# A change to a kernel

A Trainium2 kernel in Tile. Each change is traced through the code before it is run; then its result is given, and at the end why.

## The inputs

The reference program's inputs, by name, type and shape:

~~~text
L0_attn_x: float32 [4, 512, 128]
L0_attn_w_down_q: float32 [64, 128]
L0_attn_w_down_kv: float32 [64, 128]
L0_attn_w_up_q: float32 [1024, 64]
L0_attn_w_up_k: float32 [1024, 64]
L0_attn_w_up_v: float32 [1024, 64]
L0_attn_w_out: float32 [128, 1024]
L0_attn_ln_scale: float32 [128]
L0_attn_ln_bias: float32 [128]
L0_ffn_gate_w: float32 [8, 128]
L0_ffn_gate_b: float32 [8]
L0_ffn_w1: float32 [8, 128, 512]
L0_ffn_b1: float32 [8, 512]
L0_ffn_w3: float32 [8, 128, 512]
L0_ffn_b3: float32 [8, 512]
L0_ffn_w2: float32 [8, 256, 128]
L0_ffn_b2: float32 [8, 128]
L0_ffn_sw1: float32 [128, 512]
L0_ffn_sb1: float32 [512]
L0_ffn_sw3: float32 [128, 512]
L0_ffn_sb3: float32 [512]
L0_ffn_sw2: float32 [256, 128]
L0_ffn_sb2: float32 [128]
L1_attn_Wq: float32 [128, 128]
L1_attn_bq: float32 [128]
L1_attn_Wk: float32 [128, 128]
L1_attn_bk: float32 [128]
L1_attn_Wv: float32 [128, 128]
L1_attn_bv: float32 [128]
L1_attn_Wo: float32 [128, 128]
L1_attn_bo: float32 [128]
L1_attn_beta: float32 [16]
L1_ffn_router_w: float32 [8, 128]
L1_ffn_lora_down: float32 [8, 16, 128]
L1_ffn_lora_up: float32 [8, 128, 16]
L2_attn_W_q: float32 [128, 128]
L2_attn_b_q: float32 [128]
L2_attn_W_k: float32 [128, 128]
L2_attn_b_k: float32 [128]
L2_attn_W_v: float32 [128, 128]
L2_attn_b_v: float32 [128]
L2_attn_W_o: float32 [128, 128]
L2_attn_b_o: float32 [128]
L2_ffn_Wg: float32 [128, 8]
L2_ffn_W1: float32 [8, 128, 512]
L2_ffn_W2: float32 [8, 512, 128]
L3_attn_Wq: float32 [128, 128]
L3_attn_bq: float32 [128]
L3_attn_Wk: float32 [128, 128]
L3_attn_bk: float32 [128]
L3_attn_Wv: float32 [128, 128]
L3_attn_bv: float32 [128]
L3_attn_Wo: float32 [128, 128]
L3_attn_bo: float32 [128]
L3_ffn_W_r: float32 [128, 128]
L3_ffn_W_k: float32 [128, 128]
L3_ffn_W_v: float32 [128, 128]
L3_ffn_mu_r: float32 [128]
L3_ffn_mu_k: float32 [128]
~~~

## The kernel

This version passes the check below. Parts that the changes do not touch are left out, as marked.

~~~python
import math
from contextlib import ExitStack
from types import SimpleNamespace
import numpy as np
import concourse.bass as bass
import concourse.tile as tile
from concourse import mybir
from concourse._compat import with_exitstack
F32 = mybir.dt.float32
AF = mybir.ActivationFunctionType
ALU = mybir.AluOpType
AX = mybir.AxisListType
PSUM = bass.MemoryType.PSUM
P = 128
B, S, D = 4, 512, 128
NT = S // P
EPS = 1e-5
# ... lines 18 to 21 left out
H, DH = 16, 8
NG, NJ = 4, 4
# ... lines 24 to 54 left out
    back = np.zeros((P, NG, P))
# ... lines 56 to 60 left out
    pick = np.zeros((P, 32))
# ... lines 62 to 64 left out
    spread = np.zeros((NG, 32, P))
# ... lines 66 to 69 left out
    one = np.zeros((P, 4, 32))
# ... lines 71 to 89 left out
    c["rope"] = np.concatenate([np.tile(cos2, (2, 1)), np.tile(sin2, (2, 1))], axis=1)
# ... lines 91 to 112 left out
        up.append(np.stack([w.T, swapped.T], axis=1))
# ... lines 114 to 160 left out
def tile_macaron(ctx: ExitStack, tc: tile.TileContext, a: dict, out: bass.AP):
# ... lines 162 to 173 left out
    with tc.tile_pool(name="psl", bufs=1, space=PSUM) as psl:
# ... lines 175 to 181 left out
def program(ctx: ExitStack, tc: tile.TileContext, a: dict, out: bass.AP, worst):
    nc = tc.nc
    cons = ctx.enter_context(tc.tile_pool(name="cons", bufs=1))
    keep = ctx.enter_context(tc.tile_pool(name="keep", bufs=1))
    smalls = [ctx.enter_context(tc.tile_pool(name="tiny", bufs=4))]
    tiny = SimpleNamespace(tile=lambda *args, **kw: smalls[-1].tile(*args, **kw))
    ps = ctx.enter_context(tc.tile_pool(name="ps", bufs=2, space=PSUM))
    def big():
        return ps.tile([P, 2, 512], F32, tag="big", name="big", bufs=3)
    def one():
        return ps.tile([P, 512], F32, tag="one", name="one", bufs=2)
# ... lines 193 to 210 left out
    ident = load(cons, "c_ident")
    lower = load(cons, "c_lower").rearrange("p (a b) -> p a b", a=NE)
    root = cons.tile([P, NT], F32, tag="root", name="root")
    nc.vector.memset(root, -0.5)
    def layernorm_parts(src, dst, engine=nc.vector):
        st = tiny.tile([P, NT, 6], F32, tag="st", name="st")
        mv = tiny.tile([P, NT, 2], F32, tag="mv", name="mv")
# ... lines 218 to 220 left out
        rs = tiny.tile([P, NT], F32, tag="rs", name="rs")
# ... lines 222 to 234 left out
        for _ in layernorm_parts(src, dst):
            pass
    def transposed(src):
        pt = one()
# ... lines 239 to 241 left out
    def normed(b):
        xn = keep.tile([P, NT, D], F32, tag="xn", name="xn", bufs=3)
        layernorm(x[b], xn)
        xnT = keep.tile([P, S], F32, tag=f"xnT{b}", name=f"xnT{b}")
# ... lines 246 to 251 left out
    def ranks(v, n):
        shape = [P, n, NE, NE]
        other, this = v.unsqueeze(2).to_broadcast(shape), v.unsqueeze(3).to_broadcast(shape)
# ... lines 255 to 310 left out
        po = one()
# ... lines 312 to 316 left out
    def l0_ffn(w, work):
        for b in range(B):
            xn, xnT = normed(b)
# ... lines 320 to 338 left out
    def by_expert(w, rooms, key):
# ... lines 340 to 342 left out
        def kept(shape, tag, dt=F32):
            return keep.tile(shape, dt, tag=tag, name=tag)
        m12 = kept([P, B, 2, NT, NE], "m12")
        rows = kept([P, B, 2, NT], "rows")
# ... lines 347 to 351 left out
        own, other, start = (kept([P, B, NE], t) for t in ("own", "other", "start"))
# ... lines 353 to 362 left out
        def route(b, work, rows_pool=None, slow=False):
            if rows_pool is None:
                xn = keep.tile([P, NT, D], F32, tag="xn", name="xn", bufs=3)
            else:
                xn = rows_pool.tile([P, NT, D], F32, tag="xn4", name="xn4")
# ... lines 368 to 391 left out
            before = pp[:, : (NT + 1) * NE].rearrange("p (t e) -> p t e", e=NE)
# ... lines 393 to 396 left out
            at = work.tile([P, NT, NE], F32, tag="at", name="at")
# ... lines 398 to 479 left out
        def plan(work):
# ... lines 481 to 488 left out
            made = work.tile([P, B + 1, NE], F32, tag="made", name="made")
# ... lines 490 to 499 left out
            first = work.tile([P, B, NE], F32, tag="first", name="first")
# ... lines 501 to 529 left out
            def places():
# ... lines 531 to 555 left out
        def tiles(work, iwho, later=()):
            units = [list(range(2 * u, min(2 * u + 2, NTL))) for u in range((NTL + 1) // 2)]
            nu = len(units)
            st = {u: {} for u in range(nu)}
            def fetch(u):
                xs = work.tile([P, 2, D], F32, tag="xs", name="xs", bufs=5)
                for k, i in enumerate(units[u]):
                    r = nc.values_load(iwho[0:1, 1, i : i + 1], engines=(ENG.SP,), min_val=0, max_val=ROOM * NE - P, skip_runtime_bounds_check_because="a tile's row")
                    got = nc.sync.dma_start(out=xs[:, k, :], in_=sorted_x[bass.ds(r, P), :]).ins
                    for s in sent:
                        tc.add_manual_dep(got, s.name, mybir.DependencyInfo(mybir.DependencyClass.Sync, mybir.DependencyReason.DATA), reason="rows of all tokens")
# ... lines 567 to 645 left out
        def back(b, work, late=3):
            got = []
            def add():
                t, j, y = got.pop(0)
                tc.keep_in_program_order(nc.vector.scalar_tensor_tensor(x[b][:, t, :], y, share[:, b, j, t : t + 1], x[b][:, t, :], ALU.mult, ALU.add))
            for t in range(NT):
                for j in range(2):
                    y = work.tile([P, D], F32, tag="yg", name="yg", bufs=5)
                    nc.gpsimd.indirect_dma_start(out=y, out_offset=None, in_=sorted_y[: done(b) * P, :], in_offset=bass.IndirectOffsetOnAxis(ap=ito[:, b, j, t : t + 1], axis=0), bounds_check=done(b) * P - 1, oob_is_err=False)
                    got.append((t, j, y))
                    if len(got) > late:
                        add()
                    yield
            while got:
                add()
            yield
        return SimpleNamespace(route=route, common=common, fold=fold, plan=plan, tiles=tiles, back=back, ready=ready)
    def chain(*parts):
        for p in parts:
            yield from p
    def step(unit, n=1):
        for _ in range(n):
            next(unit, None)
    def finish(unit):
        for _ in unit:
            pass
# ... lines 672 to 677 left out
    def l0_attn(w, work):
        rope = w["c_rope"].rearrange("p (m s) -> p m s", m=2)
        pair = w["c_pair"][:L0_H, :].rearrange("p (c m) -> p c m", m=P)
        scale = 1.0 / math.sqrt(L0_DH)
        NP = L0_H // 2
# ... lines 683 to 686 left out
        def begin(b):
            xa = keep.tile([P, NT, D], F32, tag="xn", name="xa", bufs=3)
# ... lines 689 to 695 left out
            cT = work.tile([P, S], F32, tag="cT", name="cT", bufs=2)
# ... lines 697 to 699 left out
            for t in range(NT):
                pv = big()
# ... lines 702 to 704 left out
            U = work.tile([P, NP, S], F32, tag="U", name="U")
            sums = work.tile([L0_H, S], F32, tag="sums", name="sums")
# ... lines 707 to 709 left out
        def prepare(hp, cT):
            n0 = 2 * (hp % 2)
            for row, dst in ((0, qs), (64, ks)):
                pq = big()
                for m in range(2):
                    nc.tensor.matmul(pq[:, m, :], lhsT=w["w_up_qk"][row : row + 64, m, hp * P : (hp + 1) * P], rhs=cT[row : row + 64, :], start=True, stop=True)
# ... lines 716 to 720 left out
            rows = []
# ... lines 722 to 738 left out
        late = []
        def attend(hp, V, U, sums):
            for n, h in heads_of(hp):
# ... lines 742 to 752 left out
                def values(h=h, pT=pT):
# ... lines 754 to 758 left out
                    row = work.tile([65, S], F32, tag="row", name="row", bufs=2)
                    nc.scalar.copy(row[64:65, :], po[64:65, :])
                    nc.sync.dma_start(out=sums[h : h + 1, :], in_=row[64:65, :])
                late.append(values)
        def end(b, U, sums):
            late.pop()()
            nc.vector.reciprocal(sums, sums)
            for hp in range(NP):
                pr = one()
                nc.tensor.matmul(pr, lhsT=pair[:, hp, :], rhs=sums, start=True, stop=True)
                nc.vector.tensor_tensor(U[:, hp, :], U[:, hp, :], pr, ALU.mult)
            po = one()
            for t in range(NT):
                for hp in range(NP):
                    nc.tensor.matmul(po[:, t * P : (t + 1) * P], lhsT=U[:, hp, t * P : (t + 1) * P], rhs=w["w_out"][:, hp, :], start=(hp == 0), stop=(hp == NP - 1))
            plus_equals(b, po)
        todo = [(b, hp) for b in range(B) for hp in range(NP)]
        made = {0: begin(0)}
        in_turns(prepare(0, made[0][0]))
        for n, (b, hp) in enumerate(todo):
            ahead = []
            if n + 1 < len(todo):
                b1, hp1 = todo[n + 1]
                if hp1 == 0:
                    made[b1] = begin(b1)
                ahead = [prepare(hp1, made[b1][0])]
            in_turns(attend(hp, *made[b][1:]), *ahead)
            if hp == NP - 1:
                end(b, *made[b][2:])
    def watch(col, z, r):
        nc.vector.tensor_tensor_reduce(out=z, in0=r, in1=z, scale=1.0, scalar=0.0, op0=ALU.add, op1=ALU.max, accum_out=worst[:, col : col + 1])
    def values_to_outputs(w, pairs):
        wvo = w["w_out"]
        for h2 in range(2):
            pw = big()
            for q in range(4):
                hp = 4 * h2 + q
                for u in range(2):
                    r = slice(64 * u, 64 * u + 64)
                    nc.tensor.matmul(pw[r, u, q * P : (q + 1) * P], lhsT=pairs[r, hp, :], rhs=w["w_out"][r, hp, :], start=True, stop=True)
# ... lines 799 to 804 stand in the diff
        nc.gpsimd.tensor_tensor(x[b], x[b], xa, ALU.add)
        yield from layernorm_parts(xa, xa)
        yield
        hT = keep.tile([P, S], F32, tag=f"xnT{b}", name=f"hT{b}")
        nc.vector.tensor_scalar(hT, transposed(xa), w["ln_scale"], w["ln_bias"], ALU.mult, ALU.add)
        yield
        pd = one()
        nc.tensor.matmul(pd, lhsT=w["w_down"], rhs=hT, start=True, stop=True)
        cT = work.tile([P, S], F32, tag="cT", name="cT", bufs=bufs)
        nc.scalar.copy(cT, pd)
        pv = one()
        for t in range(NT):
            nc.tensor.matmul(pv[:, t * 64 : (t + 1) * 64], lhsT=hT[:, t * P : (t + 1) * P], rhs=w["w_down"][:, 64:128], start=True, stop=True)
        V = work.tile([P, NT, 64], F32, tag="V", name="V", bufs=bufs)
# ... lines 819 to 846 stand in the diff
                r = slice(64 * u, 64 * u + 64)
                nc.tensor.matmul(sT[:, u, :], lhsT=k[r, t * P : (t + 1) * P], rhs=q[r, :], start=True, stop=True)
            nc.scalar.activation(pT[:, :, t % 2, :], sT, AF.Exp, scale=scale)
        def add_up(half, s, pT):
            if half == 0:
                nc.vector.tensor_tensor(s, pT[:, :, 0, :], pT[:, :, 1, :], ALU.add)
            else:
                for m in range(2):
                    nc.vector.tensor_tensor(s, s, pT[:, :, m, :], ALU.add)
        def value(t, po, V, pT):
            for u in range(2):
                r = slice(64 * u, 64 * u + 64)
                nc.tensor.matmul(po[r, :], lhsT=V[:, t, :], rhs=pT[:, u, t % 2, :], start=(t == 0), stop=(t == NT - 1), tile_position=(0, 64 * u))
        def end(b, U, sums):
            pz = one()
            for k in range(4):
                for c in range(4):
                    nc.tensor.matmul(pz[32 * c : 32 * c + 32, :], lhsT=pick[:, k, :], rhs=sums[k // 2][:, 2 * c + k % 2, :], start=(k == 0), stop=(k == 3), tile_position=(0, 32 * c))
            r = work.tile([P, S], F32, tag="rsum", name="rsum")
            nc.vector.reciprocal(r, pz)
            watch(b, pz, r)
            yield
            for k in range(2):
                for c2 in range(2):
                    pr = big()
                    for m in range(2):
                        c = 2 * c2 + m
                        nc.tensor.matmul(pr[:, m, :], lhsT=spread[32 * c : 32 * c + 32, k, :], rhs=r[32 * c : 32 * c + 32, :], start=True, stop=True)
                    u = U[k][:, 2 * c2 : 2 * c2 + 2, :]
                    nc.vector.tensor_tensor(u, u, pr, ALU.mult)
                yield
            po = one()
            for t in range(NT):
                for hp in range(NP):
# ... lines 881 to 888 stand in the diff
                if next(f, f) is f:
                    fs.remove(f)
                    return True
        def aside(n):
            for _ in range(n):
                if next(side, None) is not MORE:
                    return
        for n, (b, hp) in enumerate(todo):
            if hp == 0:
                U, sums = [], []
            if hp % 4 == 0:
                U.append(work.tile([P, NP // 2, S], F32, tag="U", name="U", bufs=3))
                sums.append(work.tile([P, L0_H // 2, S], F32, tag="sums", name="sums", bufs=2))
            pTs = []
            for half in range(2):
                pTs.append(work.tile([P, 2, 2, S], F32, tag="pT", name="pT", bufs=3))
                for t in (2 * half, 2 * half + 1):
                    if t == NT - 1 and n + 1 < len(todo):
                        if n + 2 < len(todo):
# ... lines 908 to 915 stand in the diff
            else:
                aside(2)
            advance(begins)
            po = one()
            for half in range(2):
                for t in (2 * half, 2 * half + 1):
                    value(t, po, made[b][1], pTs[half])
                add_up(half, sums[hp // 4][:, 2 * (hp % 4) : 2 * (hp % 4) + 2, :], pTs[half])
            nc.scalar.copy(U[hp // 4][:, hp % 4, :], po)
            if advance(ends):
                side = late(b - 1)
            else:
                aside(2)
            if hp == NP - 1:
                finish(side)
                ends.append(end(b, U, sums))
            if early:
                step(early[0], 2)
            advance(begins)
            if b + 1 < B and hp == NP - 6:
                finish(early.pop(0))
                begins.append(l0_begin(b + 1, w, work, made, 2))
        finish(chain(*ends))
        return late(B - 1)
    deep = [4]
    def normed_parts(b, work, got, engine=nc.vector, bufs=None):
        xn = work.tile([P, NT, D], F32, tag="xns", name="xns", bufs=bufs or deep[0])
        yield from layernorm_parts(x[b], xn, engine)
        yield
        xnT = keep.tile([P, S], F32, tag=f"xnT{b}", name=f"xnT{b}")
        nc.scalar.copy(xnT, transposed(xn))
        got += [xn, xnT]
# ... lines 948 to 956 left out
    def lora(b, w, work):
        got = []
        yield from normed_parts(b, work, got, nc.scalar)
        xn, xnT = got
# ... lines 961 to 976 left out
        nc.scalar.activation(dT, pd, AF.Identity, scale=gate)
# ... lines 978 to 986 left out
    def l1_scaled(w, work):
        rs = work.tile([P, H], F32, tag="rs1", name="rs1")
# ... lines 989 to 994 left out
    def l1_attn(s, w, work, qkv):
        got = []
        yield from normed_parts(s, work, got, nc.scalar)
        xnT = got[1]
        add_row(s, w["l1_bo"])
        t3 = work.tile([P, NT, 3 * D], F32, tag=f"qkv{s}", name=f"qkv{s}")
        for t2 in range(NT // 2):
            pq = big()
# ... lines 1003 to 1015 left out
        else:
# ... lines 1017 to 1021 left out
            for m, u in enumerate(seen):
                pr = work.tile([P, NT, D], F32, tag="pr", name="pr", bufs=4)
# ... lines 1024 to 1038 left out
            for m, u in enumerate(seen):
                pv = work.tile([P, NT, D], F32, tag="pv", name="pv", bufs=4)
                nc.vector.tensor_tensor(heads(pv), heads(qkv[u][:, :, 2 * D :]), sc[:, :, :, m].unsqueeze(3).to_broadcast([P, NT, H, DH]), ALU.mult)
                values.append(pv)
        pt = one()
# ... lines 1044 to 1049 left out
        po = one()
# ... lines 1051 to 1057 left out
    def padded_attn(n, w, work, causal):
        sel = w["c_sel"].rearrange("p (g h) -> p g h", g=NG)
        back = w["c_back"].rearrange("p (g m) -> p g m", g=NG)
        wq, wk, wv, wo = (w[f"{n}_w{k}"] for k in "qkvo")
        bq, bk, bv, bo = (w[f"{n}_b{k}"] for k in "qkvo")
        scale = 1.0 / math.sqrt(DH)
# ... lines 1064 to 1069 left out
        def begin(b):
            xn, xnT = normed(b)
            add_row(b, bo)
            v = V[b % 2]
            pv = one()
# ... lines 1075 to 1083 left out
            return xnT, work.tile([P, NG, S], F32, tag="U", name="U")
        def prepare(g, xnT, got):
            qT = work.tile([P, S], F32, tag="qT", name="qT", bufs=2)
            kT = work.tile([P, S], F32, tag="kT", name="kT", bufs=2)
            for dst, wt, bt in ((qT, wq, bq), (kT, wk, bk)):
                pq = one()
# ... lines 1090 to 1093 left out
            for t in range(NT):
                cols = (t + 1) * P if causal else S
# ... lines 1096 to 1111 left out
        late = []
        def attend(b, g, U, qa, kT):
            pTs = [work.tile([P, 2, NT, S], F32, tag="pT", name="pT", bufs=2) for _ in range(NJ // 2)]
            for t in range(NT):
# ... lines 1116 to 1123 left out
                for j2 in range(NJ // 2):
                    nc.scalar.activation(pTs[j2][:, :, t, q0:], sT[j2][:, :, q0:], AF.Exp, scale=scale)
                yield
                if t == 0 and late:
                    late.pop()()
                    yield
            def values():
                po = one()
                for t in range(NT):
                    q0 = t * P if causal else 0
                    for j in range(NJ):
                        nc.tensor.matmul(po[32 * j : 32 * j + 32, q0:], lhsT=V[b % 2][:, t, NJ * g + j, :], rhs=pTs[j // 2][:, j % 2, t, q0:], start=(t == 0), stop=(t == NT - 1), tile_position=(0, 32 * j))
                nc.vector.tensor_copy(U[:, g, :], po)
            late.append(values)
        def end(b, U):
            late.pop()()
            pz = one()
            for g in range(NG):
                nc.tensor.matmul(pz[:H, :], lhsT=sel[:, g, :], rhs=U[:, g, :], start=(g == 0), stop=(g == NG - 1))
            r = work.tile([H, S], F32, tag="rsum", name="rsum", bufs=2)
            nc.vector.reciprocal(r, pz[:H, :])
            for g in range(NG):
                pr = one()
                nc.tensor.matmul(pr, lhsT=back[:H, g, :], rhs=r, start=True, stop=True)
                nc.vector.tensor_tensor(U[:, g, :], U[:, g, :], pr, ALU.mult)
            po = one()
            for t in range(NT):
                for g in range(NG):
                    nc.tensor.matmul(po[:, t * P : (t + 1) * P], lhsT=U[:, g, t * P : (t + 1) * P], rhs=wo[:, g, :], start=(g == 0), stop=(g == NG - 1))
            plus_equals(b, po)
        todo = [(b, g) for b in range(B) for g in range(NG)]
        made, ready = {0: begin(0)}, []
        in_turns(prepare(0, made[0][0], ready))
        for n, (b, g) in enumerate(todo):
            ahead, got = [], []
            if n + 1 < len(todo):
                b1, g1 = todo[n + 1]
                if g1 == 0:
                    made[b1] = begin(b1)
                ahead = [prepare(g1, made[b1][0], got)]
            in_turns(attend(b, g, made[b][1], *ready), *ahead)
# ... lines 1165 to 1171 stand in the diff
        for t in V:
            nc.gpsimd.memset(t, 1.0)
        made = {}
        def begin(k):
            layer, b, causal = rows[k]
            xn = keep.tile([P, NT, D], F32, tag="xn", name="xn", bufs=3)
            yield from layernorm_parts(x[b], xn)
            add_row(b, w[layer + "_bo"])
            yield
            xnT = keep.tile([P, S], F32, tag=f"xnT{b}", name=f"xnT{b}")
            nc.scalar.copy(xnT, transposed(xn))
            yield
            pv = one()
            for t in range(NT):
                nc.tensor.matmul(pv[:, t * P : (t + 1) * P], lhsT=xnT[:, t * P : (t + 1) * P], rhs=w[layer + "_wv"], start=True, stop=True)
            bv = w[layer + "_bv"].rearrange("p (h d) -> p h d", d=DH)
            for t in range(NT):
                nc.vector.tensor_tensor(V[k % 2][:, t, :, :DH], pv[:, t * P : (t + 1) * P].rearrange("p (h d) -> p h d", d=DH), bv, ALU.add)
            yield
            pq = big()
            for m, which in enumerate("kq"):
                nc.tensor.matmul(pq[:, m, :], lhsT=w[f"{layer}_w{which}s"], rhs=xnT, start=True, stop=True)
            kT = work.tile([P, S], F32, tag="qkk", name="qkk", bufs=2)
            nc.vector.tensor_scalar(kT, pq[:, 0, :], w[f"{layer}_bks"], None, ALU.add)
            qT = work.tile([P, NG, S], F32, tag="qkq", name="qkq", bufs=2)
            made[k] = qT, kT
            for g in range(NG):
                nc.vector.tensor_scalar(qT[:, g, :], pq[:, 1, :], w[f"{layer}_bqs"], turn[:, g : g + 1], ALU.add, ALU.mult)
                if g % 2:
                    yield
        def score(k, g, t):
            qT, kT = made[k][0][:, g, :], made[k][1]
            causal = rows[k][2]
            n = S - t * P if causal else S
            sT = [big() for _ in range(NJ // 2)]
            for j in range(NJ):
                r = slice(32 * j, 32 * j + 32)
                nc.tensor.matmul(sT[j // 2][:, j % 2, :n], lhsT=kT[r, t * P : (t + 1) * P], rhs=qT[r, S - n :], start=True, stop=True)
            pT = [work.tile([P, 2, S], F32, tag="pT", name="pT", bufs=6) for _ in range(NJ // 2)]
            for j2 in range(NJ // 2):
                nc.scalar.activation(pT[j2][:, :, :n], sT[j2][:, :, :n], AF.Exp, scale=scale)
                if causal:
                    d = pT[j2][:, :, :P]
                    nc.vector.tensor_tensor(d, d, w["c_tri"].unsqueeze(1).to_broadcast([P, 2, P]), ALU.min)
            return pT
        def value(k, g, t, po, pT):
            n = S - t * P if rows[k][2] else S
            for j in range(NJ):
                nc.tensor.matmul(po[32 * j : 32 * j + 32, S - n :], lhsT=V[k % 2][:, t, NJ * g + j, :], rhs=pT[j // 2][:, j % 2, :n], start=(t == 0), stop=(t == NT - 1), tile_position=(0, 32 * j))
        def end(k, U):
            layer, b, causal = rows[k]
            pz = one()
            for g in range(NG):
                nc.tensor.matmul(pz[32 * g : 32 * g + 32, :], lhsT=pick, rhs=U[:, g, :], start=True, stop=True, tile_position=(0, 32 * g))
            r = work.tile([P, S], F32, tag="rsum", name="rsum")
            nc.vector.reciprocal(r, pz)
            watch((B if causal else 2 * B) + b, pz, r)
            yield
            for g2 in range(2):
                pr = big()
                for m in range(2):
                    g = 2 * g2 + m
                    nc.tensor.matmul(pr[:, m, :], lhsT=spread[32 * g : 32 * g + 32, :], rhs=r[32 * g : 32 * g + 32, :], start=True, stop=True)
                u = U[:, 2 * g2 : 2 * g2 + 2, :]
                nc.vector.tensor_tensor(u, u, pr, ALU.mult)
            yield
            po = one()
            for t in range(NT):
# ... lines 1240 to 1245 stand in the diff
        finish(begin(0))
        pTs, po, U = {}, None, None
        for r in range(2 * len(todo) + 1):
            n, h = divmod(r, 2)
            pTs[r] = []
            if n < len(todo):
                k, g = todo[n]
                pTs[r].append(score(k, g, 2 * h))
            for f in begins:
                step(f)
            side(ended, True)
            if r:
                n1, h1 = divmod(r - 1, 2)
                k1, g1 = todo[n1]
                if h1 == 0:
                    po = one()
                    if g1 == 0:
                        U = work.tile([P, NG, S], F32, tag="U", name="U", bufs=2)
                for m in range(2):
                    value(k1, g1, 2 * h1 + m, po, pTs[r - 1][m])
                if ends and next(ends[0], ends) is ends:
                    ends.pop()
# ... lines 1268 to 1274 stand in the diff
                step(f)
            side(ended, True)
            if n < len(todo):
                pTs[r].append(score(k, g, 2 * h + 1))
            side(ended, False)
# ... lines 1280 to 1286 stand in the diff
        v = pl[:, : NT * NE].rearrange("p (t e) -> p t e", t=NT)
        for t in range(NT):
            nc.tensor.matmul(v[:, t, :], lhsT=xnT[:, t * P : (t + 1) * P], rhs=w["l2_wg"], start=True, stop=True)
        nc.vector.tensor_copy(lg, v)
    def l2_gates(sh, m, n, gt):
        pick = tiny.tile([P, n, NE], F32, tag="pick", name="pick", bufs=2)
        nc.vector.scalar_tensor_tensor(pick, sh, 0.5, m, ALU.mult, ALU.mult)
        nc.vector.tensor_reduce(gt, pick, AX.X, ALU.add)
    def l2_counts(before, m, w):
        nc.tensor.matmul(before, lhsT=w["c_before"], rhs=m, start=True, stop=False)
        for u in range(NT - 1):
            nc.tensor.matmul(before[:, u + 1 :, :], lhsT=w["c_ones"], rhs=m[:, u : u + 1, :].to_broadcast([P, NT - 1 - u, NE]), start=False, stop=(u == NT - 2))
    def l2_slots(before, m, n, first, none):
        pos = tiny.tile([P, n, NE], F32, tag="pos", name="pos", bufs=1)
        nc.vector.tensor_tensor(pos, before, m, ALU.mult)
        place = tiny.tile([P, n], F32, tag="place", name="place", bufs=2)
        nc.vector.tensor_reduce(place, pos, AX.X, ALU.add)
        slot = tiny.tile([P, n], F32, tag="slot", name="slot", bufs=2)
        k = first.shape[1]
        split = lambda v: v.rearrange("p (i t) e -> p i t e", i=k)
        at = tiny.tile([P, n, NE], F32, tag="at2", name="at2", bufs=1)
        nc.vector.tensor_tensor(split(at), split(m), first.unsqueeze(2).to_broadcast([P, k, n // k, NE]), ALU.mult)
# ... lines 1309 to 1313 left out
    def l2_ffn(w, work, rows):
        routes, rest = l2_parts(w, work, rows)
        return chain(together(*routes) if len(rows) == 2 else chain(*routes), rest)
    def l2_parts(w, work, rows):
        NP = NE // 2
        NH = HID // P
        nr = len(rows)
# ... lines 1321 to 1323 left out
        def route(i, b):
            got = []
            yield from normed_parts(b, work, got, nc.scalar, 2)
            xn, xnT = got
            lg = tiny.tile([P, NT, NE], F32, tag="lg", name="lg", bufs=2)
            l2_shares(xnT, w, lg)
            sh = exps(lg, NT)
            yield
            to_shares(sh, NT)
            m = chosen(sh, NT, 1)
            l2_gates(sh, m, NT, gates[i])
            pp = one()
            before = pp[:, : NT * NE].rearrange("p (t e) -> p t e", t=NT)
            l2_counts(before, m, w)
            slot = l2_slots(before, m, NT, w["c_slot0"].unsqueeze(1), 2 * NE * CAP)
            px = one()
            ds = []
            for t in range(NT):
                d = work.tile([P, NE * CAP], F32, tag="disp", name="disp", bufs=8)
                nc.vector.tensor_scalar(d, w["c_iota"], slot[:, t : t + 1], None, ALU.is_equal)
                nc.tensor.matmul(px, lhsT=xn[:, t, :], rhs=d, start=(t == 0), stop=(t == NT - 1))
                ds.append(d)
            nc.scalar.copy(Xe[:, :, i, :], px.rearrange("p (e c) -> p e c", e=NE))
            for q in range(NP):
                pt = one()
                for t in range(NT):
                    nc.tensor.transpose(pt[:, t * P : (t + 1) * P], ds[t][:, q * P : (q + 1) * P], ident)
                nc.scalar.copy(sent[i][:, q, :], pt)
                yield
        def rest():
# ... lines 1354 to 1383 left out
    def l2_pair(w, work, rows, rooms, key):
# ... lines 1385 to 1391 left out
        xns = [work.tile([P, NT, D], F32, tag="xns", name="xns", bufs=deep[0]) for _ in range(2)]
        parts = [layernorm_parts(x[b], xn) for b, xn in zip(rows, xns)]
        for _ in range(2):
# ... lines 1395 to 1399 left out
        for b, xn in zip(rows, xns):
# ... lines 1401 to 1418 left out
        before = pp[:, : n * NE].rearrange("p (t e) -> p t e", t=n)
# ... lines 1420 to 1441 left out
        for _ in range(3):
# ... lines 1443 to 1445 left out
        pt = big()
# ... lines 1447 to 1473 left out
        for _ in range(2):
            yield WAIT
        late = []
# ... lines 1477 to 1491 left out
    def l3_others(w, pool):
        nmu = pool.tile([P, 2], F32, tag="nmu", name="nmu")
        nc.vector.tensor_scalar(nmu, w["l3_mu"], -1.0, 1.0, ALU.mult, ALU.add)
        w["nmu"] = nmu
    def l3_ffn(b, w, work, last):
        mu, nmu = w["l3_mu"], w["nmu"]
        xn = work.tile([P, NT, D], F32, tag="xns", name="xns", bufs=deep[0])
        yield from layernorm_parts(x[b], xn)
        yield LATER
        xnT = keep.tile([P, S], F32, tag=f"xnT{b}", name=f"xnT{b}")
        nc.scalar.copy(xnT, transposed(xn))
        yield WAIT
        mixed = []
        for m in range(2):
            t0 = work.tile([P, S], F32, tag=f"t{m}", name=f"t{m}")
# ... lines 1507 to 1510 left out
        xr, xk = mixed
        yield LATER
        pkr = big()
        nc.tensor.matmul(pkr[:, 0, :], lhsT=w["l3_wk"], rhs=xk, start=True, stop=True)
        for t in range(NT):
            nc.tensor.matmul(pkr[:, 1, t * P : (t + 1) * P], lhsT=xr[:, t * P : (t + 1) * P], rhs=w["l3_wr"], start=True, stop=True)
        kT = work.tile([P, S], F32, tag="kT3", name="kT3")
        nc.scalar.activation(kT, pkr[:, 0, :], AF.Relu)
        r = work.tile([P, S], F32, tag="r3", name="r3")
# ... lines 1520 to 1522 left out
        pv = one()
        for t in range(NT):
            nc.tensor.matmul(pv[:, t * P : (t + 1) * P], lhsT=kT[:, t * P : (t + 1) * P], rhs=w["l3_wv"], start=True, stop=True)
# ... lines 1526 to 1539 left out
    def sub(f, w, *args):
        with tc.tile_pool(name="work", bufs=1, reuse_waits="tile") as work:
            f(w, work, *args)
    attn_keys = ["w_down", "w_up_qk", "w_out", "ln_scale", "ln_bias", "c_rope"]
    with tc.tile_pool(name="w0", bufs=1, reuse_waits="tile") as wp:
        if worst is None:
            w0 = loads(wp, ["gate_w", "w13", "b1", "b3", "w2", "b2", "c_ones"] + attn_keys, ["gate_b"])
# ... lines 1547 to 1549 left out
            w0["w_up_v"] = w0["c_pair"] = wv
            sub(l0_ffn, w0)
            sub(l0_attn, w0)
            sub(l0_ffn, w0)
        else:
            w0 = loads(wp, ["gate_w", "c_before", "c_ones", "c_room"], ["gate_b"])
            behind, later = [], []
            head = tc.alloc_tile_pool(name="attn", bufs=1, reuse_waits="tile")
            w0.update(loads(head, [k for k in attn_keys if k != "w_up_qk"] + ["c_pick0", "c_spread0"], later=behind))
            w0["w_up_qk"] = head.tile([P, L0_H * L0_DH], F32, tag="w_up_qk", name="w_up_qk")
            behind.append((w0["w_up_qk"], a["w_up_qk"][:, 0, :]))
            w0.update(loads(wp, ["w13", "bs", "w2", "b2"], later=later))
# ... lines 1562 to 1565 left out
            with tc.tile_pool(name="work", bufs=1, reuse_waits="tile") as work:
                w0.update(loads(work, ["c_less"]))
# ... lines 1568 to 1570 left out
                w0.update(loads(work, ["c_place", "c_stride"]))
# ... lines 1572 to 1574 left out
                mix = by_expert(w0, rooms, 1)
                routes = [mix.route(b, wp, work if b == B - 1 else None) for b in range(B)]
                shared = [mix.common(b, work) for b in range(B)]
                fold = mix.fold()
                rest = chain(fold, *shared)
                for k in range(24):
                    for b in range(B):
                        if k >= 4 * b:
                            step(routes[b])
                    if k > 4:
                        step(rest)
                finish(chain(*routes))
# ... lines 1587 to 1593 stand in the diff
                    elif next(first, first) is first and mix.ready(1):
                        step(second)
                values_to_outputs(w0, pairs)
                finish(chain(first, second))
                zeros = work.tile([P, D], F32, tag="zeros", name="zeros")
                nc.gpsimd.memset(zeros, 0.0)
                for px, py in pair_rooms:
                    for e in range(NE):
                        nc.sync.dma_start(out=px[e * P : (e + 1) * P, :], in_=zeros)
                        nc.sync.dma_start(out=py[2 * S + e * P : 2 * S + (e + 1) * P, :], in_=zeros)
# ... lines 1604 to 1610 stand in the diff
            with tc.tile_pool(name="work", bufs=1, reuse_waits="tile") as work:
                w0.update(loads(work, ["c_place", "c_stride"]))
                with tc.tile_pool(name="common", bufs=1, side="right", reuse_waits="tile") as cw:
                    shared = [mix2.common(b, cw) for b in range(B)]
                    in_turns(rest, chain(*shared[:3]))
                    iwho, places = mix2.plan(work)
                    finish(shared[3])
                smalls.append(right[0])
                right.append(tc.alloc_tile_pool(name="l1", bufs=1, side="right", reuse_waits="tile"))
                qkv = [None] * B
                l1 = [chain(mix2.back(b, right[2]), l1_row(b, w1, right[2], qkv)) for b in range(B)]
                live = list(range(B))
                for _ in mix2.tiles(work, iwho):
                    step(places)
                    for b in live[:3]:
                        if mix2.ready(b) and next(l1[b], live) is live:
                            live.remove(b)
    with tc.tile_pool(name="w13", bufs=1, reuse_waits="tile") as wp:
        if worst is None:
            smalls.append(ctx.enter_context(tc.tile_pool(name="tiny2", bufs=4, side="right")))
        behind = []
        w2 = loads(wp, ["c_ones", "c_before", "l2_wg", "c_slot0", "c_slot01", "c_spare"], later=behind)
        w2.update(loads(wp, ["l2_w1", "l2_w2"], later=behind))
        wa = loads(wp, ["c_sel", "c_back"] if worst is None else ["c_pick", "c_spread", "c_turn", "c_tri"], later=behind)
        if worst is None:
            wa.update(loads(wp, ["c_mask_qk", "c_mask_kq"], later=behind))
        s = "" if worst is None else "s"
        for n in ("l2", "l3"):
            wa.update(loads(wp, [f"{n}_{k}" for k in ("wq" + s, "wk" + s, "wv", "wo", "bq" + s, "bk" + s)], [f"{n}_bv", f"{n}_bo"], later=behind))
        w3 = loads(wp, ["l3_mu"], later=behind)
        for k in "rkv":
            w3["l3_w" + k] = load(wp, "l3f_w" + k, later=behind)
        with tc.tile_pool(name="work", bufs=1, reuse_waits="tile") as work:
# ... lines 1644 to 1646 left out
            l3_others(w3, wp)
            if worst is None:
                w1, qkv = l1_weights(work), [None] * B
                finish(chain(*[l1_row(b, w1, work, qkv) for b in range(B)]))
            else:
                routes, early = l2_parts(w2, work, (0, 1))
                with tc.manual_schedule(engines={mybir.EngineType.PE}):
                    while live:
# ... lines 1655 to 1660 left out
                        if not any(routes):
                            step(early)
                    finish(chain(*[r for r in routes if r], early))
# ... lines 1664 to 1666 left out
        if worst is None:
            for n, causal in (("l2", True), ("l3", False)):
                def mixture(w, work):
                    w["c_iota"] = load(work, "c_iota")
                    finish(l2_ffn(w, work, range(B)))
                sub(mixture, w2)
                if not causal:
                    sub(lambda w, work: finish(chain(*[l3_ffn(b, w, work, False) for b in range(B)])), w3)
                sub(lambda w, work: padded_attn(n, w, work, causal), wa)
            sub(lambda w, work: finish(chain(*[l3_ffn(b, w, work, True) for b in range(B)])), w3)
        else:
            deep[0] = 3
            rows = [(n, b, causal) for n, causal in (("l2", True), ("l3", False)) for b in range(B)]
            with tc.tile_pool(name="work", bufs=1, reuse_waits="tile") as work:
                def mixture(i, key):
                    return l2_pair(w2, work, (2 * i, 2 * i + 1), pair_rooms[i], key)
                def channels(last, *bs):
                    return [l3_ffn(b, w3, work, last) for b in bs]
# ... lines 1685 to 1691 stand in the diff
                        finish(chain(*plan.pop(0)[2]))
                        state.next = None
                def side(k, whole):
                    for _ in range(3 if whole else 2):
                        if not plan or plan[0][0] > k or (state.next in (PE, LATER) and not whole):
                            return
                        streams = plan[0][2]
                        state.next = next(streams[0], streams)
                        if state.next is streams:
                            state.next = None
                            streams.pop(0)
                            if not streams:
# ... lines 1704 to 1711 stand in the diff
    from concourse.bass_utils import run_bass_kernel_spmd as _run
    nc = _bacc.Bacc("TRN2", target_bir_lowering=False, num_devices=1)
    arrays, args = {}, {}
    for name, v in laid_out({k: np.asarray(v) for k, v in inputs.items()}).items():
        arrays[f"in_{name}"] = v
        args[name] = nc.dram_tensor(f"in_{name}", v.shape, mybir.dt.from_np(v.dtype), kind="ExternalInput").ap()
    out = nc.dram_tensor("out", (B * S, D), F32, kind="ExternalOutput").ap()
    with tile.TileContext(nc) as tc:
        tile_macaron(tc, args, out)
    r = _run(nc, [arrays], core_ids=[0])
    return r.results[0]["out"].reshape(B, S, D)
~~~

## The check

Each version is built for the chip and then run in the instruction-level simulator with its race detector on. The run must end, and the outputs must be finite and agree with the reference within bounds. A version can fail by a data race, a semaphore race, a deadlock, NaN or inf, wrong values, a read of memory that it has not written, or a refusal by the build. The simulator fills memory that was never written with NaN and refuses most reads of bytes that still belong to an earlier tile. Tile gives a tile its slot at its first write; tiles of one tag take their slots in the order in which the code first writes them, while other ready work may be reordered; a deadlock over slots is found when the kernel is built. The race detector takes semaphore waits and drains, with what follows from them, as order. Queue order serves between TensorE's matmuls and transposes, except in the row-tile case below; on another engine it does not order a compute instruction's write after an earlier compute instruction's read, whatever the distance. It also counts as data races, when nothing orders them, two engines on one PSUM bank and 32-partition quadrant, reads included; two matmuls from different row tiles of one tiling mode into one bank and quadrant; and two Pool instructions in which different Q7 cores both read or both write the same 16 partitions, the cores being counted from each operand's start partition. A wait on an engine's compute instruction covers its earlier compute instructions. Most reads of SBUF or PSUM bytes last written under another tensor's name are refused, padding included.

## Change 1, to the kernel above

~~~diff
--- before.py
+++ after.py
@@ -799,6 +799,22 @@
             for u in range(2):
                 r = slice(64 * u, 64 * u + 64)
                 nc.vector.tensor_copy(wvo[r, 4 * h2 : 4 * h2 + 4, :].rearrange("p h d -> p (h d)"), pw[r, u, :])
+    def l0_project(hp, cT, w, pool):
+        pq = big()
+        for k, row in enumerate((0, 64)):
+            nc.tensor.matmul(pq[:, k, :], lhsT=w["w_up_qk"][row : row + 64, hp * P : (hp + 1) * P], rhs=cT[row : row + 64, :], start=True, stop=True)
+        qk = pool.tile([P, 2, S], F32, tag="qk", name="qk", bufs=3)
+        nc.scalar.copy(qk, pq)
+        other = pool.tile([P, 2, S], F32, tag="other", name="other", bufs=2)
+        for m in range(2):
+            nc.sync.dma_start(out=other[m::2], in_=qk[1 - m :: 2])
+        return qk, other
+    def l0_turned(w, qk, other):
+        rope = w["c_rope"].rearrange("p (m s) -> p m s", m=2)
+        for v, m in ((qk, 0), (other, 1)):
+            nc.vector.tensor_tensor(v, v, rope[:, m, :].unsqueeze(1).to_broadcast([P, 2, S]), ALU.mult)
+        nc.vector.tensor_tensor(qk, qk, other, ALU.add)
+        return qk[:, 0, :], qk[:, 1, :]
     def l0_begin(b, w, work, made, bufs):
         xa = keep.tile([P, NT, D], F32, tag="xn", name="xa", bufs=3)
         yield from layernorm_parts(x[b], xa)
@@ -819,28 +835,12 @@
         nc.vector.tensor_copy(V.rearrange("p t d -> p (t d)"), pv[:, : NT * 64])
         made[b] = cT, V
         yield
-    def l0_attn_quick(w, work, made, early, late):
-        rope = w["c_rope"].rearrange("p (m s) -> p m s", m=2)
+    def l0_attn_quick(w, work, head, made, first, early, late):
         pick = w["c_pick0"].rearrange("p (a c) -> p a c", c=32)
         spread = w["c_spread0"].rearrange("p (a m) -> p a m", m=P)
         scale = 1.0 / math.sqrt(L0_DH)
         NP = L0_H // 2
         wvo = w["w_out"]
-        def project(hp, cT):
-            pq = big()
-            for k, row in enumerate((0, 64)):
-                nc.tensor.matmul(pq[:, k, :], lhsT=w["w_up_qk"][row : row + 64, hp * P : (hp + 1) * P], rhs=cT[row : row + 64, :], start=True, stop=True)
-            qk = work.tile([P, 2, S], F32, tag="qk", name="qk", bufs=3)
-            nc.scalar.copy(qk, pq)
-            other = work.tile([P, 2, S], F32, tag="other", name="other", bufs=2)
-            for m in range(2):
-                nc.sync.dma_start(out=other[m::2], in_=qk[1 - m :: 2])
-            return qk, other
-        def turned(qk, other):
-            for v, m in ((qk, 0), (other, 1)):
-                nc.vector.tensor_tensor(v, v, rope[:, m, :].unsqueeze(1).to_broadcast([P, 2, S]), ALU.mult)
-            nc.vector.tensor_tensor(qk, qk, other, ALU.add)
-            return qk[:, 0, :], qk[:, 1, :]
         def score(t, q, k, pT):
             sT = big()
             for u in range(2):
@@ -881,8 +881,7 @@
                     nc.tensor.matmul(po[:, t * P : (t + 1) * P], lhsT=U[hp // 4][:, hp % 4, t * P : (t + 1) * P], rhs=wvo[:, hp, :], start=(hp == 0), stop=(hp == NP - 1))
             plus_equals(b, po)
         todo = [(b, hp) for b in range(B) for hp in range(NP)]
-        raw = {n: project(n, made[0][0]) for n in range(2)}
-        qk = {0: turned(*raw[0])}
+        raw, qk = first
         ends, begins, side = [], [], iter(())
         def advance(fs):
             for f in list(fs):
@@ -908,8 +907,8 @@
                             b1, hp1 = todo[n + 2]
                             if hp1 == 0:
                                 finish(chain(*begins))
-                            raw[n + 2] = project(hp1, made[b1][0])
-                        qk[n + 1] = turned(*raw[n + 1])
+                            raw[n + 2] = l0_project(hp1, made[b1][0], w, head)
+                        qk[n + 1] = l0_turned(w, *raw[n + 1])
                     score(t, *qk[n], pTs[half])
             if advance(ends):
                 side = late(b - 1)
@@ -1165,7 +1164,7 @@
             if g == NG - 1:
                 end(b, made[b][1])
             ready = got
-    def padded_attn_quick(rows, w, work, before, side):
+    def padded_attn_quick(rows, w, work, before, side, w3):
         pick, spread, turn = w["c_pick"], w["c_spread"], w["c_turn"]
         scale = 1.0 / math.sqrt(DH)
         V = [work.tile([P, NT, H, 32], F32, tag=f"V{m}", name=f"V{m}") for m in range(2)]
@@ -1240,6 +1239,85 @@
                 for g in range(NG):
                     nc.tensor.matmul(po[:, t * P : (t + 1) * P], lhsT=U[:, g, t * P : (t + 1) * P], rhs=w[layer + "_wo"][:, g, :], start=(g == 0), stop=(g == NG - 1))
             plus_equals(b, po)
+        def end_all(k, U):
+            layer, b, _ = rows[k]
+            N = S // 2
+            cols = [slice(i * N, (i + 1) * N) for i in range(2)]
+            tiles = [range(i * NT // 2, (i + 1) * NT // 2) for i in range(2)]
+            r = work.tile([P, S], F32, tag="rsum", name="rsum")
+            z = work.tile([P, S], F32, tag="qkk", name="z", bufs=2)
+            xn = work.tile([P, NT, D], F32, tag="xns", name="xns", bufs=deep[0])
+            xnT = keep.tile([P, S], F32, tag=f"xnT{b}", name=f"xnT{b}")
+            mixed = [work.tile([P, S], F32, tag=f"t{m}", name=f"t{m}") for m in range(2)]
+            kT = work.tile([P, S], F32, tag="kT3", name="kT3")
+            half = lambda t, i: t[:, tiles[i].start : tiles[i].stop, :]
+            for t in mixed:
+                nc.vector.memset(t[:, 0:1], 0.0)
+            for c in cols:
+                pz = one()
+                for g in range(NG):
+                    nc.tensor.matmul(pz[32 * g : 32 * g + 32, :N], lhsT=pick, rhs=U[:, g, c], start=True, stop=True, tile_position=(0, 32 * g))
+                nc.vector.reciprocal(r[:, c], pz[:, :N])
+                nc.scalar.copy(z[:, c], pz[:, :N])
+            for c in cols:
+                pr = big()
+                for g in range(NG):
+                    nc.tensor.matmul(pr[:, g // 2, g % 2 * N : (g % 2 + 1) * N], lhsT=spread[32 * g : 32 * g + 32, :], rhs=r[32 * g : 32 * g + 32, c], start=True, stop=True)
+                u = U[:, :, c]
+                nc.vector.tensor_tensor(u, u, pr.rearrange("p a (c n) -> p (a c) n", c=2), ALU.mult)
+            st = tiny.tile([P, NT, 6], F32, tag="st", name="st")
+            mv = tiny.tile([P, NT, 2], F32, tag="mv", name="mv")
+            rs = tiny.tile([P, NT], F32, tag="rs", name="rs")
+            for i in range(2):
+                po = one()
+                for j, t in enumerate(tiles[i]):
+                    for g in range(NG):
+                        nc.tensor.matmul(po[:, j * P : (j + 1) * P], lhsT=U[:, g, t * P : (t + 1) * P], rhs=w[layer + "_wo"][:, g, :], start=(g == 0), stop=(g == NG - 1))
+                v = half(x[b], i)
+                nc.vector.tensor_tensor(v, v, po[:, :N].rearrange("p (t d) -> p t d", d=D), ALU.add)
+                for t in tiles[i]:
+                    nc.vector.bn_stats(st[:, t, :], x[b][:, t, :])
+                    nc.vector.bn_aggr(mv[:, t, :], st[:, t, :])
+                ts = slice(tiles[i].start, tiles[i].stop)
+                nc.vector.tensor_scalar(rs[:, ts], mv[:, ts, 1], EPS, None, ALU.add)
+                nc.gpsimd.tensor_tensor(rs[:, ts], rs[:, ts], root[:, ts], ALU.pow)
+            for i in range(2):
+                for t in tiles[i]:
+                    nc.vector.tensor_scalar(xn[:, t, :], x[b][:, t, :], mv[:, t, 0:1], rs[:, t : t + 1], ALU.subtract, ALU.mult)
+                pt = one()
+                for j, t in enumerate(tiles[i]):
+                    nc.tensor.transpose(pt[:, j * P : (j + 1) * P], xn[:, t, :], ident)
+                nc.scalar.copy(xnT[:, cols[i]], pt[:, :N])
+            for i in range(2):
+                lo = max(cols[i].start, 1)
+                for m in (1, 0):
+                    t0 = mixed[m]
+                    nc.vector.tensor_scalar(t0[:, lo : cols[i].stop], xnT[:, lo - 1 : cols[i].stop - 1], w3["nmu"][:, m : m + 1], None, ALU.mult)
+                    nc.vector.scalar_tensor_tensor(t0[:, cols[i]], xnT[:, cols[i]], w3["l3_mu"][:, m : m + 1], t0[:, cols[i]], ALU.mult, ALU.add)
+            xr, xk = mixed
+            halves = []
+            rr = work.tile([P, S], F32, tag="r3", name="r3")
+            for i in range(2):
+                pkr = big()
+                nc.tensor.matmul(pkr[:, 0, :N], lhsT=w3["l3_wk"], rhs=xk[:, cols[i]], start=True, stop=True)
+                for j, t in enumerate(tiles[i]):
+                    nc.tensor.matmul(pkr[:, 1, j * P : (j + 1) * P], lhsT=xr[:, t * P : (t + 1) * P], rhs=w3["l3_wr"], start=True, stop=True)
+                k3 = kT[:, cols[i]]
+                nc.scalar.activation(k3, pkr[:, 0, :N], AF.Relu)
+                r3 = rr[:, cols[i]]
+                nc.scalar.activation(r3, pkr[:, 1, :N], AF.Tanh, scale=0.5)
+                nc.vector.tensor_tensor(k3, k3, k3, ALU.mult)
+                halves.append(r3)
+            for i in range(2):
+                pv = one()
+                for j, t in enumerate(tiles[i]):
+                    nc.tensor.matmul(pv[:, j * P : (j + 1) * P], lhsT=kT[:, t * P : (t + 1) * P], rhs=w3["l3_wv"], start=True, stop=True)
+                r3, v = halves[i], half(x[b], i)
+                nc.vector.scalar_tensor_tensor(r3, r3, 1.0, pv[:, :N], ALU.add, ALU.mult)
+                nc.vector.scalar_tensor_tensor(v, r3.rearrange("p (t d) -> p t d", d=D), 0.25, v, ALU.mult, ALU.add)
+                o = b * S + i * N
+                nc.sync.dma_start(out=out[o : o + N, :].rearrange("(t p) d -> p t d", p=P), in_=v)
+            watch(2 * B + b, z, r)
         todo = [(k, g) for k in range(len(rows)) for g in range(NG)]
         begins, ends, ended = [], [], -1
         before(0)
@@ -1268,7 +1346,7 @@
                     ended += 1
                 if h1:
                     nc.vector.tensor_copy(U[:, g1, :], po)
-                    if g1 == NG - 1:
+                    if g1 == NG - 1 and k1 + 1 < len(rows):
                         ends.append(end(k1, U))
                         step(ends[0])
             for f in begins:
@@ -1280,7 +1358,8 @@
             if r and n < len(todo) and g == NG - 2 and h == 0 and k + 1 < len(rows):
                 before(k + 1)
                 begins = [begin(k + 1)]
-        finish(chain(*ends))
+        before(len(rows))
+        end_all(len(rows) - 1, U)
     PE, LATER, WAIT = "PE", "PE later", "wait"
     def l2_shares(xnT, w, lg):
         pl = one()
@@ -1587,7 +1666,15 @@
                 iwho, places = mix.plan(work)
                 finish(rest)
                 made = {}
-                first, second = chain(places, mix.back(0, wp), l0_begin(0, w0, head, made, 1)), mix.back(1, wp)
+                pair01 = {}, {}
+                def projected():
+                    raw, qk = pair01
+                    for n in range(2):
+                        raw[n] = l0_project(n, made[0][0], w0, head)
+                        yield
+                    qk[0] = l0_turned(w0, *raw[0])
+                    yield
+                first, second = chain(places, mix.back(0, wp), l0_begin(0, w0, head, made, 1), projected()), mix.back(1, wp)
                 for _ in mix.tiles(work, iwho, later[3:]):
                     if not mix.ready(0):
                         step(places)
@@ -1604,7 +1691,7 @@
             mix2 = by_expert(w0, rooms, 2)
             with tc.tile_pool(name="work", bufs=1, reuse_waits="tile") as work:
                 with tc.manual_schedule(engines={mybir.EngineType.PE}):
-                    rest = l0_attn_quick(w0, work, made, [iter(())] + [mix.back(b, wp) for b in range(2, B)], lambda b: mix2.route(b, wp, slow=(b < B - 1)))
+                    rest = l0_attn_quick(w0, work, head, made, pair01, [iter(())] + [mix.back(b, wp) for b in range(2, B)], lambda b: mix2.route(b, wp, slow=(b < B - 1)))
             head.release()
             right = [tc.alloc_tile_pool(name=n, bufs=k, side="right", reuse_waits="tile") for n, k in (("tiny2", 4), ("w1", 1))]
             w1 = l1_weights(right[1])
@@ -1685,7 +1772,7 @@
                 plan = [(-1, 2, [mixture(1, "slots1")])]
                 for i in range(2):
                     plan += [(2 * i + 1, 2 * i + 4, [mixture(i, f"slots{i + 2}")] + channels(False, 2 * i)), (2 * i + 1, 2 * i + 5, channels(False, 2 * i + 1))]
-                plan += [(4 + b, 8, channels(True, b)) for b in range(B)]
+                plan += [(4 + b, 8, channels(True, b)) for b in range(B - 1)]
                 state = SimpleNamespace(next=None)
                 def before(k):
                     while plan and plan[0][1] <= k:
@@ -1704,8 +1791,7 @@
                                 plan.pop(0)
                         if state.next in (LATER, WAIT):
                             return
-                padded_attn_quick(rows, wa, work, before, side)
-                before(8)
+                padded_attn_quick(rows, wa, work, before, side, w3)
             right[0].release()
 def kernel(**inputs):
     import concourse.bacc as _bacc
~~~

### Trace

1. The hunks in order.
- 799: `project` and `turned` become `l0_project` and `l0_turned`. Tags "qk" (bufs=3) and "other" (bufs=2) now come from a `pool` argument; one `big()` per call.
- 819: `l0_attn_quick` gains `head` and `first` and loses its two inner functions.
- 881: `raw, qk = first` replaces two projections and one turn.
- 908: later calls use `head`.
- 1165: `padded_attn_quick` gains `w3`.
- 1240: new `end_all`, with tags "rsum", "qkk", "xns", "xnT{b}", "t0", "t1", "kT3", "r3", "st", "mv", "rs", PSUM tags "one" and "big", and a DMA to `out`.
- 1268: the last row no longer creates an `end`.
- 1280: `before(len(rows))` and `end_all(...)` replace `finish(chain(*ends))`.
- 1587: `pair01` and `projected()` are added to `first`.
- 1604, 1685, 1704: new arguments; `channels(True, b)` only for b = 0..2; `before(8)` is dropped.

2. `l0_project`: one `big()` is [P, 2, 512] F32, two banks. k=0 contracts rows 0..63 into bank 0; k=1 contracts rows 64..127 into bank 1. These are different row tiles in different banks. `nc.scalar.copy(qk, pq)` then drains both. The two DMAs write even partitions of `other` from odd partitions of `qk`, then the reverse: `other[0::2]` from `qk[1::2]`, `other[1::2]` from `qk[0::2]`. All 128 partitions are covered before `l0_turned` reads them.

3. Does `projected()` find its inputs? In `chain(places, mix.back(0, wp), l0_begin(...), projected())` the generator body runs only once `l0_begin` is exhausted, and that one executes `made[b] = cT, V`. `finish(chain(first, second))` runs out whatever the tile loop leaves, so `raw` = {0, 1} and `qk` = {0} before `l0_attn_quick` starts. At n=0 the loop makes `raw[2]` (third "qk" slot) and turns `raw[1]`, as the removed code did. The last trips are unaltered. The keys agree.

4. Is `w_up_qk` loaded before the earlier read? It is queued in `behind` after the keys which `l0_begin` uses; the line that issues `behind` is left out. `w_down` and `ln_scale` come from the same list and are already read in this phase, yet that does not decide it for `w_up_qk` and `c_rope`. Undecided on the printed lines.

5. Space: 3 × 4 KiB + 2 × 4 KiB = 20 KiB move from the attention `work` pool to `head`, which is alive together with the mixture's `work`. That pool's tiles are mostly left out, so no total can be formed. `head.release()` comes after the last use of those tiles.

6. `before(len(rows))` is `before(8)`; every plan entry has a deadline of at most 8, so all the streams are finished before `end_all`. `channels(True, b)` for b=3 is gone; `rows[7]` is ("l3", 3, False), so `end_all` does that row's attention tail, its channel FFN and its output. Rows 0..6 still get an `end` each; row 6's `end` is stepped in the remaining trips (one step on creation, the rest at `if ends and next(...)`). No output row is left out.

7. First writes in `end_all`. `memset(t[:, 0:1], 0.0)` covers column 0 of "t0" and "t1". For i=0, lo=1: columns 1..255 come from `xnT` 0..254, then columns 0..255 are read and added to; column 0 is the zero. For i=1, lo=256: columns 256..511 come from `xnT` 255..510, with column 255 already written by the first half's copy. No unwritten byte is read there. `z` and `r` are filled by both `c` trips before `watch`. `st`, `mv` and `rs` are written for tiles 0..1 and 2..3 before use.

8. Slots: `z` takes "qkk" (bufs=2) after row 6's `kT`, whose readers are in earlier trips. "rsum" has one slot, last read by row 6's `watch` and spread matmuls. "xns" has `deep[0]` = 3 and its earlier holders are finished. No cycle shows.

9. PSUM in the first loop: `pz[32 * g : 32 * g + 32, :N]` has g = 0..3 as column tiles with K=128, so one row tile and four different quadrants. The VectorE reciprocal and the ScalarE copy read the same bank in turn; Tile serializes two engines on one bank within a tensor. That pair is ordered.

10. PSUM in the second loop:
`nc.tensor.matmul(pr[:, g // 2, g % 2 * N : (g % 2 + 1) * N], lhsT=spread[32 * g : 32 * g + 32, :], rhs=r[32 * g : 32 * g + 32, c], ...)`.
With N = 256 and `pr` [P, 2, 512] F32, index a selects one 2 KiB bank.
- g=0: operands start at partition 0, row tile 0, bank 0, bytes 0..1023.
- g=1: operands start at partition 32, row tile 32, bank 0, bytes 1024..2047.
- g=2: row tile 64, bank 1, first half.
- g=3: row tile 96, bank 1, second half.

Each output covers all 128 partitions, so all four quadrants. Question: do two row tiles share a bank here? They do, for g=0 with 1 and g=2 with 3, in both trips of `c`.

11. Does anything order those pairs? The columns are disjoint, but the Trainium skill's page on PSUM states that different row tiles cannot access one bank at the same time, and that two TensorE writes from different row tiles of one tiling mode into one bank × quadrant raise the collision error, at 4 or more columns per matmul; here there are 256. The page on TensorE says that matmuls in different row groups run concurrently, starting about 4 ns apart, so issue order keeps them no distance apart. Tile gives two TensorE instructions on a tensor queue order only, which does not serve across row tiles of one tiling mode in one bank and quadrant. No other instruction with a wait stands between g=0 and g=1: both need only `r[:, c]` and `pr`'s slot. The old `end` wrote `pr[:, m, :]`, one whole bank per row tile, so it had no such pair. `score` (bank j % 2 of `sT[j // 2]`) also gives each row tile its own bank. The pair is unordered.

12. The rest of `end_all`. The `rearrange("p a (c n) -> p (a c) n", c=2)` maps g to (g // 2, g % 2) with strides 512 and 256, which merge. The `po`, `pt`, `pkr` and `pv` matmuls contract 128 rows, one row tile. `nc.gpsimd.tensor_tensor(rs..., root..., ALU.pow)` has SBUF operands only. The output DMA's `(t p) d -> p t d` view over 256 rows gives [128, 2, 128], as `v` has. `tensor_tensor_reduce` with `z` in SBUF is legal. Nothing further is found.

13. Ranking: the space of step 5 and the load of step 4 are open on unseen lines. The bank conflict of step 10 follows from printed indices, arises on every schedule that keeps PE's written order, and lies in code that always runs on the quick path. The forecast is a data race report on `pr`'s bank 0 between the g=0 and g=1 spread matmuls.

Verdict before the run: it fails with a data race (chance of passing: 4 in 100).

### Result

The version failed with a data race.

~~~text
PsumBankConflict: PSUM bank conflict (core 0): PE WRITE(big_11266) and the earlier PE WRITE(big_11266) both use PSUM bank 4, partitions 0-31, and nothing orders them: the earlier instruction is PE instruction #3734 and engine PE is only synchronized with PE instructions through #3729. PSUM collision: two Tensor Engine matmuls from different row tiles (stationary operands at SBUF partitions 0 and 32, tiling mode 32x128) write the same PSUM bank quadrant (partitions 0-127 and 0-127) without ordering. The PE array runs different row tiles of one tiling mode concurrently; on trn2 this is NRT error 1004 (PSUM_COLLISION) at 4 or more fp32 columns per matmul and silently wrong sums at 1-2 columns.
Prior Instruction I-11267 :  PE Matmult wait:S[DVE_49]>=2292 out=[dt.float32@big_11266_set:[[1024, 128], [1, 256]]] in=[dt.float32@rsum_11243_set:[[512, 32], [1, 256]], dt.float32@w_c_spread_6452_set:[[128, 32], [1, 128]]] start_tensor_calc=True stop_tensor_calc=True tile_size=(32, 128) tile_position=(0, 0) 
Current Instruction I-11268 :  PE Matmult out=[dt.float32@big_11266_set+256:[[1024, 128], [1, 256]]] in=[dt.float32@rsum_11243_set+16384:[[512, 32], [1, 256]], dt.float32@w_c_spread_6452_set+4096:[[128, 32], [1, 128]]] start_tensor_calc=True stop_tensor_calc=True tile_size=(32, 128) tile_position=(32, 0) 
~~~

## Trying a fix

Steps 10 and 11 found this: I-11267 is g=0 and I-11268 is g=1, at `big_11266`+256, PSUM bank 4, row tiles 0 and 32. A repair can give row tiles separate banks; two `big()` tiles per `c` do so and keep the half-width pipeline.

~~~diff
--- before.py
+++ after.py
@@ -1261,9 +1261,11 @@
                 nc.scalar.copy(z[:, c], pz[:, :N])
             for c in cols:
-                pr = big()
-                for g in range(NG):
-                    nc.tensor.matmul(pr[:, g // 2, g % 2 * N : (g % 2 + 1) * N], lhsT=spread[32 * g : 32 * g + 32, :], rhs=r[32 * g : 32 * g + 32, c], start=True, stop=True)
-                u = U[:, :, c]
-                nc.vector.tensor_tensor(u, u, pr.rearrange("p a (c n) -> p (a c) n", c=2), ALU.mult)
+                for g2 in range(2):
+                    pr = big()
+                    for m in range(2):
+                        g = 2 * g2 + m
+                        nc.tensor.matmul(pr[:, m, :N], lhsT=spread[32 * g : 32 * g + 32, :], rhs=r[32 * g : 32 * g + 32, c], start=True, stop=True)
+                    u = U[:, 2 * g2 : 2 * g2 + 2, c]
+                    nc.vector.tensor_tensor(u, u, pr[:, :, :N], ALU.mult)
             st = tiny.tile([P, NT, 6], F32, tag="st", name="st")
             mv = tiny.tile([P, NT, 2], F32, tag="mv", name="mv")
~~~

Each spread matmul now has a bank of its own inside `pr`, as in `end`. Four `big()` tiles pass through three slots; the fourth waits for the first one's multiply, which is already issued and depends on nothing later, so no deadlock follows and no space is added. The run reached the last row before failing, so the moved projections probably hold. A fault in the rest of `end_all` could still be hidden behind the first. Chance of passing: 86 in 100.

The patched version passed the check.

The pass confirms that the bank conflict is gone and that nothing behind it in `end_all`, nor the moved projections, fails the check; no run tested those hunks alone, and the patched version was not run on a chip. The patch cures the fault. It gives up the single multiply over all four groups, and each `c` now takes two `big()` tiles instead of one.

## Why change 1 failed

The rule that decides the case is in the Trainium skill's page on PSUM: two row tiles of one tiling mode may not write one bank and quadrant unordered, and disjoint columns do not help. Before the change, `end` protected the same matmuls by writing `pr[:, m, :]`, one bank per row tile. A chip would be harmed: the page reports error 1004 from 4 columns up.

On a chip. This kernel was not run on a chip.

The trace in hindsight. Steps 10 and 11 decided it, and both hold. Steps 4 and 5 rested on left-out lines, the issue of `behind` and the pool sizes, and said so. The patched version differs from the failing one in the printed spread loop alone, so its pass settles both doubts for the check.

To carry over. When a loop over 32-row operand slices is repacked to half-width outputs, list the row tile, PSUM bank and quadrants of each matmul: unordered writes from two row tiles of one tiling mode to disjoint columns of one bank and quadrant still collide, so each needs its own bank or quadrant, or an ordering.
